# A change to a kernel

A Trainium2 kernel in raw Bass. Each change is traced through the code before it is run; then its result is given, and at the end why.

## The inputs

From the reference program:

~~~python
kernel_name = 'mk_gnn_ffn_d2_gnn_r32_11a4a8'
~~~

The reference program's inputs, by name, type and shape:

~~~text
x: float32 [256, 512]
src: int32 [8448]
dst: int32 [8448]
edge_type_4: int32 [8448]
edge_weight: float32 [8448]
L0_gnn_W: float32 [512, 512]
L0_gnn_b: float32 [512]
L0_gnn_diffusion_weights: float32 [4]
L0_ffn_ln1_g: float32 [512]
L0_ffn_ln1_b: float32 [512]
L0_ffn_Wq: float32 [512, 512]
L0_ffn_bq: float32 [512]
L0_ffn_Wk: float32 [512, 512]
L0_ffn_bk: float32 [512]
L0_ffn_Wv: float32 [512, 512]
L0_ffn_bv: float32 [512]
L0_ffn_Wo: float32 [512, 512]
L0_ffn_bo: float32 [512]
L0_ffn_gate_W: float32 [512, 8]
L0_ffn_gate_b: float32 [8]
L0_ffn_W1: float32 [8, 512, 2048]
L0_ffn_b1: float32 [8, 2048]
L0_ffn_W2: float32 [8, 2048, 512]
L0_ffn_b2: float32 [8, 512]
L1_gnn_W_self: float32 [512, 512]
L1_gnn_b_self: float32 [512]
L1_gnn_W_rel: float32 [4, 512, 512]
L1_gnn_b_rel: float32 [4, 512]
L1_gnn_ln1_g: float32 [512]
L1_gnn_ln1_b: float32 [512]
L1_gnn_ln2_g: float32 [512]
L1_gnn_ln2_b: float32 [512]
L1_gnn_W_ffn1: float32 [512, 1024]
L1_gnn_b_ffn1: float32 [1024]
L1_gnn_W_ffn2: float32 [1024, 512]
L1_gnn_b_ffn2: float32 [512]
L1_ffn_W: float32 [7, 160, 160]
L1_ffn_b: float32 [7, 160]
~~~

## The kernel

This version passes the check below. Parts that the changes do not touch are left out, as marked.

~~~python
from contextlib import ExitStack
import numpy as np
import concourse.bass as bass
from concourse import mybir
ALU = mybir.AluOpType
ACT = mybir.ActivationFunctionType
F32 = mybir.dt.float32
BF16 = mybir.dt.bfloat16
F16 = mybir.dt.float16
I32 = mybir.dt.int32
AX_X = mybir.AxisListType.X
ds = bass.ds
P = 128
N = 256
D = 512
NT = N // P
KD = D // P
H, HD = 8, 64
NE, FF = 8, 2048
NF = FF // P
R = 4
F2 = 2 * D
NF2 = F2 // P
# ... lines 24 to 26 left out
NG = CH // GC
GX = NE - 2
GPE = 3
EARLY = NG - GX * GPE
WD = 32
NW = N // WD
UNROLL = 11
# ... lines 34 to 39 stand in the diff
ROUND = 12582912.0
SLOT = 4096
V_BQ, V_BK, V_BF1, V_GA, V_GB = 0, 4, 8, 16, 22
NV = 28
# ... lines 44 to 47 left out
def build(nc, a):
    with ExitStack() as ctx:
        def sb(name, shape, dt=F32):
            return ctx.enter_context(nc.sbuf_tensor(name, shape, dt))
        def sem(name):
            return ctx.enter_context(nc.semaphore(name))
        ps = ctx.enter_context(nc.psum_tensor("ps", [P, 8, 512], F32))
# ... lines 55 to 57 left out
        xn = sb("xn", [P, NT, D])
        xnT = sb("xnT", [P, KD, N])
        rel = sb("rel", [P, NT, N * R])
        iota = sb("iota", [P, N * R], F16)
        ident = sb("ident", [P, P])
# ... lines 63 to 67 left out
        vec = sb("vec", [P, NV])
# ... lines 69 to 98 left out
        feat = sb("feat", [P, 2, NT, 3])
# ... lines 100 to 102 left out
        def view(base, at, shape, dt=None):
# ... lines 104 to 110 left out
        KW = KD * D
        W0, Wq, Wk, Wv, Wo = (view(pre, i * KW, (KD, D)) for i in range(5))
        s6, s7 = ring[:, 6, :], ring[:, 7, :]
        qT, kT, vR, oR = (view(s6, i * 1024, sh) for i, sh in enumerate(((KD, N), (KD, N), (NT, D), (NT, D))))
        oT = xnT
        B, S, A, M1, Q = (view(s7, i * 512, (NT, N)) for i in range(5))
# ... lines 117 to 121 left out
        sortT = view(pre, NF * N, (KD, 2 * N))
# ... lines 123 to 139 left out
        Wf1 = view(ring[:, 3, :], 0, (KD, F2))
        Wf2 = view(ring[:, 4, :], 0, (NF2, D))
        GWA = view(ring[:, 5, :], 0, (GL, GE))
        GWB = view(ring[:, 5, :], GL * GE, (GL, GE))
        GW0 = ring[0:3, 5, 2 * GL * GE:2 * GL * GE + GE]
        UT = view(pre, 0, (KD, R, N))
        hT = view(pre, NF * N, (NF2, N))
        ghA = pre[:, NF * N + NF2 * N:NF * N + NF2 * N + 4 * N].rearrange("p (l q n) -> p l q n", l=2, q=2)
        ghB = pre[:, NF * N + NF2 * N + 4 * N:NF * N + NF2 * N + 8 * N].rearrange("p (l q n) -> p l q n", l=2, q=2)
        h0T = pre[0:3, NF * N + NF2 * N + 8 * N:NF * N + NF2 * N + 10 * N]
        outrow = view(pre, NF * N, (NT, D))
        x_in, edge_in, w0_in, small_in, rows_in, gate_in = map(sem, ("x_in", "edge_in", "w0_in", "small_in", "rows_in", "gate_in"))
        qkvo_in = [sem(f"w{c}_in") for c in "qkvo"]
# ... lines 153 to 155 left out
        wrel_in, wself_in, wf1_in, wf2_in, gw_in, rowsb_in = map(
# ... lines 157 to 160 left out
        dve_step = sem("dve_step")
# ... lines 162 to 164 left out
        b_ready, bt_done, a_ready, m1_done, m1_ready, m2_done, q2_ready, h_out, h_row, h_scaled, l0_done = map(sem, (
            "b_ready", "bt_done", "a_ready", "m1_done", "m1_ready", "m2_done", "q2_ready", "h_out", "h_row", "h_scaled",
            "l0_done"))
        sum0, mean0, sq0, rstd0 = map(sem, ("sum0", "mean0", "sq0", "rstd0"))
        xn0_ready, xt0_done, xt0_ready = map(sem, ("xn0_ready", "xt0_done", "xt0_ready"))
# ... lines 170 to 182 stand in the diff
            sem, ("o_done", "gate_done", "gate_max", "gate_exp", "route_ready", "cum_done", "cnt_ready", "perm_ready"))
        sort_done, sort_ready, permt_done, permt_ready = map(sem, ("sort_done", "sort_ready", "permt_done", "permt_ready"))
        srcoh_built, relrhs_built, win_done, win_added = map(
            sem, ("srcoh_built", "relrhs_built", "win_done", "win_added"))
        dstf_ready = sem("dstf_ready")
        dstt_done, span_ready, spant_done, win_ready = map(sem, ("dstt_done", "span_ready", "spant_done", "win_ready"))
        group_built, group_done, group_added = map(sem, ("group_built", "group_done", "group_added"))
        deg_done, rel_ready = sem("deg_done"), sem("rel_ready")
        h_done, hid_ready, e2_done, outs_ready = map(sem, ("h_done", "hid_ready", "e2_done", "outs_ready"))
        outst_done, rows_ready, rows_ready_act, l0ffn_done = map(sem, ("outst_done", "rows_ready", "rows_ready_act", "l0ffn_done"))
# ... lines 193 to 201 stand in the diff
        def by_width(eng, n, run):
            with eng.If(n < WIDTHS[0] + 1):
                run(WIDTHS[0])
# ... lines 205 to 208 left out
        def _(sp):
# ... lines 210 to 212 left out
            for n, w in enumerate((Wq, Wk, Wv, Wo)):
                sp.dma_start(w, a["Wqkvo"][n].rearrange("(k p) n -> p k n", p=P)).then_inc(qkvo_in[n], 16)
# ... lines 215 to 225 left out
            sp.wait_ge(ort_done, 2)
            load_slot(0, 6)
            sp.wait_ge(group_done, EARLY)
# ... lines 229 to 247 left out
            sp.dma_start(Wf1, a["W_f1"].rearrange("(k p) n -> p k n", p=P)).then_inc(wf1_in, 16)
# ... lines 249 to 251 left out
            sp.dma_start(GWA, a["GW"].rearrange("l p n -> p l n")).then_inc(gw_in, 16)
            sp.dma_start(GWB, a["GWB"].rearrange("l p n -> p l n")).then_inc(gw_in, 16)
            sp.dma_start(GW0, a["GW0"]).then_inc(gw_in, 16)
# ... lines 255 to 259 left out
        def _(pool):
# ... lines 261 to 267 left out
            nc.gpsimd.tensor_scalar(ln0[:, 1, :], ln0[:, 4, :], 1.0 / D, EPS, ALU.mult, ALU.add).then_inc(pool_step, 1)
# ... lines 269 to 273 left out
            nc.gpsimd.memset(ident[:], 0.0).then_inc(pool_step, 1)
# ... lines 275 to 288 left out
            for t in range(NT):
                nc.gpsimd.memset(rel[:, t, :], 0.0).then_inc(group_added, 1)
# ... lines 291 to 295 left out
            for n in range(NT * 6):
                if n == NT:
                    pool.wait_ge(k_done, 1)
                    nc.gpsimd.memset(sortT[:, :, N:2 * N], 0.0).then_inc(zeroed, 1)
# ... lines 300 to 304 left out
                nc.gpsimd.tensor_scalar(vpe[:, t:t + 1], mv[:, t, 1:2], EPS, None, ALU.add).then_inc(pool_step, 1)
# ... lines 306 to 309 left out
        def _(act):
            act.dma_start(x[:], a["x"].rearrange("(t p) d -> p t d", p=P)).then_inc(x_in, 16)
            act.dma_start(vec[:], a["vec"]).then_inc(small_in, 16)
# ... lines 313 to 317 left out
            for t in range(NT):
                ins = nc.scalar.activation(xn[:, t, :], x[:, t, :], ACT.Identity, accum_out=ln0[:, 3, t:t + 1])
# ... lines 320 to 322 left out
            for t in range(NT):
                ins = nc.scalar.activation(xn[:, t, :], x[:, t, :], ACT.Square, bias=ln0[:, 0, t:t + 1],
# ... lines 325 to 328 left out
            for t in range(NT):
                ins = nc.scalar.activation(xn[:, t, :], x[:, t, :], ACT.Identity, bias=ln0[:, 5, t:t + 1],
# ... lines 331 to 333 left out
            nc.scalar.activation(xnT[:], ps[:, 2:4, :].rearrange("p b (k n) -> p (b k) n", k=2), ACT.Copy).then_inc(xt0_ready, 1)
            act.wait_ge(rows_in, 32)
            for t in range(NT):
                act.wait_ge(h_out, t + 1)
                nc.scalar.activation(hR[:, t, :], ps[:, 4 + t, :], ACT.Copy).then_inc(h_row, 1)
# ... lines 339 to 349 stand in the diff
                                           bias=vec[:, V_BK + j:V_BK + j + 1])
            ins.then_inc(k_ready, 1)
            def exponentials(h):
                act.wait_ge(neg_max, h + 1)
                if h >= 3:
                    act.wait_ge(probt_done, h - 2)
                for t in range(NT):
                    ins = nc.scalar.activation(prob[:, h % 3, t, :], ps[:, h % 3, t * N:(t + 1) * N], ACT.Exp,
                                               bias=sm[:, h % 3, t:t + 1], accum_out=attsum[:, t, h:h + 1])
                ins.then_inc(exp_done, 1)
            exponentials(0)
            exponentials(1)
            for h in range(H):
                if h % 2 == 0:
                    act.wait_ge(probt_done, h + 1)
                    if h >= 2:
                        act.wait_ge(av_done, h - 1)
                    nc.scalar.activation(probT[:, 0], ps[:, 3, :].rearrange("p (u n) -> p u n", u=NT), ACT.Copy)\
# ... lines 368 to 376 stand in the diff
                                           accum_out=sm[:, 6, t:t + 1])
            ins.then_inc(gate_exp, 1)
            nc.scalar.activation(tables[:, 0:1], nhalf[:, 0:1], ACT.Gelu_apprx_tanh)
            act.wait_ge(sort_done, 1)
            nc.scalar.activation(sortT[:, 2:4, 0:N], ps[:, 3, :].rearrange("p (k n) -> p k n", k=2), ACT.Copy)\
                .then_inc(sort_ready_act, 1)
            act.wait_ge(cnt_ready, 1)
            with act.Fori(0, NE // 2) as i:
                for s in range(2):
                    e = 2 * i + s
                    n = act.value_load(cnt[0:1, ds(NE + e, 1)], min_val=0, max_val=N)
                    def gelus(w):
                        act.wait_ge(ebias_in[s], 16 * i + 16)
                        act.wait_ge(e2_done, e + 1)
                        for f in range(NF):
                            act.wait_ge(h_done, e * NF + f + 1)
                            nc.scalar.activation(hidT[:, f, 0:w], ps[:, f % HB, 0:w], ACT.Gelu_apprx_tanh,
                                                 bias=ebias[:, s, f:f + 1]).then_inc(hid_ready, 1)
                    by_width(act, n, gelus)
# ... lines 396 to 412 stand in the diff
            def adj_chunk(c, s, **flags):
                pe.wait_ge(adj_built, c + 1)
# ... lines 415 to 428 stand in the diff
            def project(t):
                for k in range(KD):
                    mm(ps[:, 4 + t, :], xnT[:, k, t * P:(t + 1) * P], W0[:, k, :], start=k == 0, stop=False)
                mm(ps[:, 4 + t, :], ones[0:1, :], b0row, start=False, stop=True).then_inc(h_out, 1)
# ... lines 433 to 437 left out
            for k in range(KD):
                for t in range(NT):
                    at = (k % 2) * N + t * P
                    ins = nc.tensor.transpose(ps[:, 2 + k // 2, at:at + P], xn[:, t, k * P:(k + 1) * P], ident[:])
# ... lines 442 to 450 left out
            for t in range(NT):
                for u in range(NT):
                    ins = nc.tensor.transpose(ps[:, 6, t * N + u * P:t * N + (u + 1) * P], B[:, u, t * P:(t + 1) * P], ident[:])
            ins.then_inc(bt_done, 1)
            project(1)
            for src, bank, ready, done in ((S, 7, a_ready, m1_done), (M1, 6, m1_ready, m2_done)):
                pe.wait_ge(ready, 1)
                for t in range(NT):
                    for m in range(NT):
                        ins = mm(ps[:, bank, t * N:(t + 1) * N], A[:, m, t * P:(t + 1) * P], src[:, m, :],
                                 start=m == 0, stop=m == NT - 1)
                ins.then_inc(done, 1)
            pe.wait_ge(h_row, NT)
            pe.wait_ge(q2_ready, 1)
            for t in range(NT):
                for k in range(NT):
                    ins = mm(ps[:, 2 + t, :], Q[:, k, t * P:(t + 1) * P], hR[:, k, :], start=k == 0, stop=k == NT - 1)
# ... lines 468 to 482 stand in the diff
                    for m in range(2):
                        ins = nc.tensor.transpose(ps[0:1, 7, m * CH:(m + 1) * CH], span[:, m:m + 1], ident[0:CH, 0:CH])
                    ins.then_inc(spant_done, 1)
            def values(t):
                for k in range(KD):
                    ins = mm(ps[:, 6 + t, :], xnT[:, k, t * P:(t + 1) * P], Wv[:, k, :], start=k == 0, stop=k == KD - 1)
                ins.then_inc(v_done, 1)
            def scores(h):
                p0, j = HD * (h % 2), h // 2
                if h >= 3:
                    pe.wait_ge(exp_done, h - 2)
                for t in range(NT):
                    ins = mm(ps[:, h % 3, t * N:(t + 1) * N], qT[p0:p0 + HD, j, t * P:(t + 1) * P], kT[p0:p0 + HD, j, :],
                             start=True, stop=True)
                ins.then_inc(score_done, 1)
            def weighted(h):
                pe.wait_ge(probt_ready[h % 2], h // 2 + 1)
                for t in range(NT):
                    for u in range(NT):
                        ins = mm(ps[:, 6 + t, h * HD:(h + 1) * HD], probT[:, h % 2, u, t * P:(t + 1) * P],
                                 vR[:, u, h * HD:(h + 1) * HD], start=u == 0, stop=u == NT - 1)
                ins.then_inc(av_done, 1)
            pe.wait_ge(qkvo_in[2], 16)
# ... lines 506 to 512 left out
            for h in range(H):
                if h + 2 < H:
                    scores(h + 2)
                pe.wait_ge(exp_done, h + 1)
                if h >= 2:
                    pe.wait_ge(probt_ready[h % 2], h // 2)
                for t in range(NT):
                    for u in range(NT):
                        ins = nc.tensor.transpose(ps[:, 3 + h % 2, u * N + t * P:u * N + (t + 1) * P],
                                                  prob[:, h % 3, t, u * P:(u + 1) * P], ident[:])
                ins.then_inc(probt_done, 1)
                if h == 1:
                    pe.wait_ge(v_ready, 1)
# ... lines 526 to 540 stand in the diff
                        ins = mm(out[:, t * WD * R:(t + 1) * WD * R], sources[:, c, t * P:(t + 1) * P],
                                 weights[:, c, :], start=c == 0, stop=c == GC - 1)
                return ins
            def early_group(g):
# ... lines 545 to 557 stand in the diff
            ins.then_inc(gate_done, 1)
            for g in range(EARLY // 2, EARLY):
                early_group(g)
            pe.wait_ge(route_ready, 1)
            for t in range(NT):
                for u in range(t + 1):
                    mm(ps[:, 5, t * NE:(t + 1) * NE], (trib if u == t else onesb)[:], picks[:, u, 1, :], start=u == 0, stop=False)
                for u in range(NT):
                    mm(ps[:, 5, t * NE:(t + 1) * NE], onesb[:], picks[:, u, 0, :], start=False, stop=u == NT - 1)
            for u in range(NT):
                ins = mm(ps[:, 5, NT * NE:(NT + 2) * NE], onesb[:], picks[:, u].rearrange("p a e -> p (a e)"),
# ... lines 569 to 571 left out
            for j in range(KD):
                for k in range(NT):
                    ins = mm(ps[:, 2 + j // 2, (j % 2) * N:(j % 2 + 1) * N], xn[:, k, j * P:(j + 1) * P], perm[:, k, :],
# ... lines 575 to 577 left out
            ins.then_inc(sort_done, 1)
            pe.wait_ge(sort_ready, 1)
# ... lines 580 to 646 left out
            def back():
                pe.wait_ge(rel_ready, 1)
                for t in range(NT):
                    for u in range(NT):
                        ins = nc.tensor.transpose(ps[:, HB, u * N + t * P:u * N + (t + 1) * P], perm[:, t, u * P:(u + 1) * P],
                                                  ident[:])
# ... lines 653 to 656 left out
            for u in range(NT):
                for j in range(KD):
                    ins = nc.tensor.transpose(ps[:, u, j * P:(j + 1) * P], outsT[:, j, u * P:(u + 1) * P], ident[:])
# ... lines 660 to 662 left out
            for t in range(NT):
                for u in range(NT):
                    if t == 0 and u == 1:
# ... lines 666 to 683 stand in the diff
                for k in range(KD):
                    mm(ps[:, 2 + t, :], xnT[:, k, t * P:(t + 1) * P], Wself[:, k, :], start=False, stop=False)
            pe.wait_ge(wrel_in, 16)
            pe.wait_ge(ut_ready, 2 * KD)
            for t in range(NT):
                for r in range(R):
# ... lines 690 to 741 stand in the diff
            steps = [0]
            def link(ins):
# ... lines 744 to 747 left out
            def measure(src, t):
                link(V.bn_stats(stats[:, t, :], src[:, t, :]))
                norms[0] += 1
                V.bn_aggr(mv[:, t, :], stats[:, t, :]).then_inc(ln_var, 1)
            def normalise(src, t, width=D):
                measure(src, t)
                dve.wait_ge(ln_rstd, norms[0])
                return V.tensor_scalar(xn[:, t, 0:width], src[:, t, 0:width], mv[:, t, 0:1], rstd[:, t:t + 1], ALU.subtract, ALU.mult)
            def normalise_affine(out, t, gain, shift):
                measure(xn, t)
                dve.wait_ge(ln_var, norms[0])
# ... lines 759 to 767 stand in the diff
            dve.wait_ge(dstf_ready, 1)
            link(V.tensor_copy(key[:], edge_i[:, 2, :]))
            link(V.scalar_tensor_tensor(key[:], dstf[:], float(R), key[:], ALU.mult, ALU.add))
# ... lines 771 to 790 left out
            link(V.tensor_reduce(sm[:, 8, :], S, AX_X, ALU.add))
# ... lines 792 to 801 left out
            link(V.scalar_tensor_tensor(Q, M1, misc[:, M_DW + 2:M_DW + 3], Q, ALU.mult, ALU.add))
            dve.wait_ge(m2_done, 1)
            V.scalar_tensor_tensor(Q, ps[:, 6, :].rearrange("p (t n) -> p t n", t=NT), misc[:, M_DW + 3:M_DW + 4], Q,
                                   ALU.mult, ALU.add).then_inc(q2_ready, 1)
            dve.wait_ge(x_in, 16)
            for t in range(NT):
                dve.wait_ge(h_scaled, t + 1)
                dve.wait_ge(l0_done, t + 1)
# ... lines 810 to 816 stand in the diff
            dve.wait_ge(xn_ready, NT)
            dve.wait_ge(xt_done, 2)
            link(V.tensor_tensor(xn[:], xn[:], rowsA[:, RA_BO, :].unsqueeze(1).broadcast_to([P, NT, D]), ALU.add))
            dve.wait_ge(small_in, 48)
            dve.wait_ge(q_done, 1)
            for j in range(KD):
                ins = V.tensor_scalar(qT[:, j, :], ps[:, 2 + j // 2, (j % 2) * N:(j % 2 + 1) * N],
                                      vec[:, V_BQ + j:V_BQ + j + 1], HD ** -0.5, ALU.add, ALU.mult)
            ins.then_inc(q_ready, 1)
            dve.wait_ge(spant_done, 1)
            for m, op in enumerate((ALU.min, ALU.max)):
                link(V.tensor_reduce(winf[:, m, :], ps[0:1, 7, m * CH:(m + 1) * CH].rearrange("p (g c) -> p g c", c=GC), AX_X, op))
# ... lines 829 to 831 left out
            V.tensor_scalar(win[:, 0:NG], winf[:, 0, :], float(R), None, ALU.mult)
# ... lines 833 to 838 left out
            def weights(out, first, col):
                for c in range(GC):
                    ins = V.tensor_scalar(out[:, c, :], iota[:, ds(col, WD * R)], key[:, ds(first + c, 1)],
                                          edge_w[:, ds(first + c, 1)], ALU.is_equal, ALU.mult)
                return ins
            def add_window(bank, col, at=0):
                part = rel[:, :, ds(col, WD * R)]
                return V.tensor_tensor(part, ps[:, bank, at:at + NT * WD * R].rearrange("p (t n) -> p t n", t=NT), part, ALU.add)
# ... lines 847 to 852 left out
            def row_max(h):
                dve.wait_ge(score_done, h + 1)
                link(V.tensor_reduce(sm[:, 4, :], ps[:, h % 3, :].rearrange("p (t n) -> p t n", t=NT), AX_X, ALU.max))
                V.tensor_scalar(sm[:, h % 3, :], sm[:, 4, :], -1.0, None, ALU.mult).then_inc(neg_max, 1)
                dve.wait_ge(neg_max, h + 1)
# ... lines 858 to 860 left out
            V.tensor_tensor(vR, ps[:, 6:8, :], rowsA[:, RA_BV, :].unsqueeze(1).broadcast_to([P, NT, D]), ALU.add).then_inc(v_ready, 1)
            for h in range(H):
                if h + 2 < H:
                    row_max(h + 2)
                if h % 2 == 1:
                    dve.wait_ge(probt_done, h + 1)
                    if h >= 2:
                        dve.wait_ge(av_done, h - 1)
                    V.tensor_copy(probT[:, 1], ps[:, 4, :].rearrange("p (u n) -> p u n", u=NT)).then_inc(probt_ready[1], 1)
            dve.wait_ge(exp_done, H)
            link(V.reciprocal(attsum[:], attsum[:]))
            dve.wait_ge(av_done, H)
# ... lines 873 to 884 stand in the diff
            link(V.tensor_reduce(sm[:, 4, :], g8[:, 0], AX_X, ALU.max))
            V.tensor_scalar(sm[:, 5, :], sm[:, 4, :], -1.0, None, ALU.mult).then_inc(gate_max, 1)
# ... lines 887 to 903 left out
            link(V.tensor_reduce(sm[:, 9, :], g8[:, 3], AX_X, ALU.add))
            for t in range(NT):
                ins = V.tensor_scalar(perm[:, t, :], iota[:, 0:N], sm[:, 9, t:t + 1], None, ALU.is_equal)
            ins.then_inc(perm_ready, 1)
            for g in range(EARLY):
# ... lines 909 to 915 stand in the diff
                    n, b = EARLY + e * GPE + m, (s * GPE + m) % 2
                    sources(srcoh[b], n * GC)
                    weights(relrhs[b], n * GC, window(n)).then_inc(group_built, 1)
                def add(m):
                    n, b = EARLY + e * GPE + m, (s * GPE + m) % 2
# ... lines 921 to 924 left out
                if groups:
                    build(0)
                    for m in range(1, GPE):
                        build(m)
                        add(m - 1)
                    add(GPE - 1)
# ... lines 931 to 962 left out
            with dve.If(wide > 0):
                dve.wait_ge(group_added, NG + NT)
                V.memset(rel[:], 0.0).then_inc(rel_cleared, 1)
                dve.wait_ge(rel_cleared, 1)
                with dve.Fori(0, NG) as g:
                    sources(srcoh[0], g * GC).then_inc(srcoh_built, 1)
                    with dve.Fori(0, NW) as w:
                        weights(relrhs[0], g * GC, w * (WD * R)).then_inc(relrhs_built, 1)
                        dve.wait_ge(win_done, g * NW + w + 1)
                        add_window(HB, w * (WD * R)).then_inc(win_added, 1)
# ... lines 973 to 981 left out
            V.tensor_copy(sorted_rows[:, 0, :], ps[:, 0, :]).then_inc(rows_ready, 1)
            for t in range(NT):
# ... lines 984 to 990 stand in the diff
                V.tensor_copy(UT[:, f, :, c * P:(c + 1) * P], ps[:, 4 + n % 4, :].rearrange("p (d r) -> p r d", r=R))\
                    .then_inc(ut_ready, 1)
            dve.wait_ge(rowsb_in, 32)
            for t in range(NT):
                dve.wait_ge(h1_done, t + 1)
# ... lines 996 to 1002 stand in the diff
            link(V.tensor_tensor(x[:], x[:], rowsB[:, RB_B2, :].unsqueeze(1).broadcast_to([P, NT, D]), ALU.add))
            for t in range(NT):
                dve.wait_ge(f2_done, t + 1)
                link(V.tensor_tensor(xn[:, t, :], ps[:, 2 + t, :], xn[:, t, :], ALU.add))
                link(normalise_affine(x, t, rowsB[:, RB_G2, :], x[:, t, :]))
                link(normalise(x, t, P))
                link(V.scalar_tensor_tensor(nib[:, t], xn[:, t, 64:128].rearrange("p (a b) -> p a b", a=4), 0.5,
# ... lines 1010 to 1012 left out
                link(V.tensor_scalar(nib[:, t, :, 1], nibm[:, t], -1.0, 16.0, ALU.mult, ALU.add))
                for q in range(2):
# ... lines 1015 to 1035 stand in the diff
            link(V.tensor_scalar(res[:], res[:], 15.0, None, ALU.min))
            for q in range(2):
                for t in range(NT):
                    link(V.tensor_scalar(oh16[:, q * NT + t, :], iota[:, 0:16], res[:, q, t:t + 1], m2[:, t:t + 1],
                                         ALU.is_equal, ALU.mult))
            for q in range(2):
                for t in range(NT):
                    o = outrow[:, t, P + 16 * q:P + 16 * (q + 1)]
                    ins = V.tensor_tensor(o, o, oh16[:, q * NT + t, :], ALU.add)
            ins.then_inc(out_ready, 1)
def kernel(**inputs):
# ... lines 1047 to 1052 left out
    def columns(v):
        return v.reshape(-1, P).T
# ... lines 1055 to 1094 left out
~~~

## The check

Each version is built for the chip and then run in the instruction-level simulator with its race detector on. The run must end, and the outputs must be finite and agree with the reference within bounds. A version can fail by a data race, a semaphore race, a deadlock, NaN or inf, wrong values, a read of memory that it has not written, or a refusal by the build. The simulator fills memory that was never written with NaN and refuses most reads of bytes that still belong to an earlier tile.

## Change 1, to the kernel above

~~~diff
--- before.py
+++ after.py
@@ -34,6 +34,7 @@
 WIDTHS = (128, 256)
 GE, GL = 160, 7
 GA, GB = P, GE - P
+LAG = 3
 OPCODE = 27
 RESULT = 2
 EPS = 1e-5
@@ -170,13 +171,11 @@
         zeroed = sem("zeroed")
         rel_cleared = sem("rel_cleared")
         xn_ready = sem("xn_ready")
-        xt_done = sem("xt_done")
-        xt_ready, xt_ready_act = sem("xt_ready"), sem("xt_ready_act")
+        xt_done, xt_ready = sem("xt_done"), sem("xt_ready")
         q_done, k_done, v_done = sem("q_done"), sem("k_done"), sem("v_done")
         q_ready, k_ready, v_ready = sem("q_ready"), sem("k_ready"), sem("v_ready")
-        score_done, neg_max, exp_done, probt_done, av_done, or_ready, ort_done, ot_ready, ot_ready_act = map(
-            sem, ("score_done", "neg_max", "exp_done", "probt_done", "av_done", "or_ready", "ort_done", "ot_ready",
-                  "ot_ready_act"))
+        score_done, neg_max, exp_done, probt_done, av_done, or_ready, ort_done, ot_ready = map(
+            sem, ("score_done", "neg_max", "exp_done", "probt_done", "av_done", "or_ready", "ort_done", "ot_ready"))
         probt_ready = [sem("probt_even_ready"), sem("probt_odd_ready")]
         sort_ready_act = sem("sort_ready_act")
         o_done, gate_done, gate_max, gate_exp, route_ready, cum_done, cnt_ready, perm_ready = map(
@@ -193,9 +192,8 @@
         u_done, ut_ready, h1_done = sem("u_done"), sem("ut_ready"), sem("h1_done")
         f1_done, f1_ready, f2_done = sem("f1_done"), sem("f1_ready"), sem("f2_done")
         feat_ready, feat_done, h0_ready = sem("feat_ready"), sem("feat_done"), sem("h0_ready")
-        ga_done = [sem(f"ga{q}_done") for q in range(2)]
-        gact_ready = [sem(f"gact{q}_ready") for q in range(2)]
-        gdve_ready = [sem(f"gdve{q}_ready") for q in range(2)]
+        layer_done = [sem(f"layer_tile{t}_done") for t in range(NT)]
+        units_ready = [sem(f"units_tile{t}_ready") for t in range(NT)]
         g_done = sem("g_done")
         out_ready = sem("out_ready")
         HB = 2
@@ -339,11 +337,12 @@
                 act.wait_ge(h_row, t + 1)
                 nc.scalar.activation(xn[:, t, :], hR[:, t, :], ACT.Copy, scale=misc[:, M_DW:M_DW + 1]).then_inc(h_scaled, 1)
             act.wait_ge(small_in, 48)
-            def columns(bank, n):
-                act.wait_ge(xt_done, 2 * n + 2)
-                nc.scalar.activation(xnT[:, 2:4, :], ps[:, bank + 1, :].rearrange("p (k n) -> p k n", k=2), ACT.Copy)\
-                    .then_inc(xt_ready_act, 1)
-            columns(0, 0)
+            def columns(dst, bank, t, transposed, count, ready):
+                act.wait_ge(transposed, count)
+                nc.scalar.activation(dst[:, :, t * P:(t + 1) * P], ps[:, bank + t, :].rearrange("p (k n) -> p k n", k=KD),
+                                     ACT.Copy).then_inc(ready, 1)
+            for t in range(NT):
+                columns(xnT, 0, t, xt_done, t + 1, xt_ready)
             act.wait_ge(k_done, 1)
             for j in range(KD):
                 ins = nc.scalar.activation(kT[:, j, :], ps[:, 4 + j // 2, (j % 2) * N:(j % 2 + 1) * N], ACT.Identity,
@@ -368,9 +367,10 @@
                         .then_inc(probt_ready[0], 1)
                 if h + 2 < H:
                     exponentials(h + 2)
-            act.wait_ge(ort_done, 2)
-            nc.scalar.activation(oT[:, 2:4, :], ps[:, 1, :].rearrange("p (k n) -> p k n", k=2), ACT.Copy).then_inc(ot_ready_act, 1)
-            columns(2, 1)
+            for t in range(NT):
+                columns(oT, 0, t, ort_done, t + 1, ot_ready)
+            for t in range(NT):
+                columns(xnT, 2, t, xt_done, NT + t + 1, xt_ready)
             act.wait_ge(gate_max, 1)
             for t in range(NT):
                 ins = nc.scalar.activation(g8[:, 1, t, :], g8[:, 0, t, :], ACT.Exp, bias=sm[:, 5, t:t + 1],
@@ -396,17 +396,24 @@
             act.wait_ge(outst_done, NT)
             nc.scalar.activation(sorted_rows[:, 1, :], ps[:, 1, :], ACT.Copy).then_inc(rows_ready_act, 1)
             nc.scalar.activation(tables[:, 1:2], nhalf[:, 0:1], ACT.Gelu)
-            columns(0, 2)
-            columns(0, 3)
-            for f in range(NF2):
-                act.wait_ge(f1_done, f + 1)
-                nc.scalar.activation(hT[:, f, :], ps[:, 4 + f % 4, 0:N], ACT.Gelu,
+            for t in range(NT):
+                columns(xnT, 0, t, xt_done, NT * 2 + t + 1, xt_ready)
+            columns(xnT, 0, 0, xt_done, NT * 3 + 1, xt_ready)
+            for n in range(NT * NF2):
+                t, f = divmod(n, NF2)
+                if n == NF2 - 2:
+                    columns(xnT, 0, 1, xt_done, NT * 3 + 2, xt_ready)
+                act.wait_ge(f1_done, n + 1)
+                nc.scalar.activation(hT[:, f, t * P:(t + 1) * P], ps[:, 4 + n % 4, 0:P], ACT.Gelu,
                                      bias=vec[:, V_BF1 + f:V_BF1 + f + 1]).then_inc(f1_ready, 1)
+            act.wait_ge(feat_done, 1)
+            nc.scalar.activation(h0T[:, 0:N], ps[0:3, 4, 0:N], ACT.Copy).then_inc(h0_ready, 1)
             for l in range(GL - 1):
-                for q in range(2):
-                    act.wait_ge(ga_done[q], l + 1)
-                    nc.scalar.activation(ghA[:, l % 2, q, :], ps[:, 2 * q, 0:N], ACT.Relu,
-                                         bias=vec[:, V_GA + l:V_GA + l + 1]).then_inc(gact_ready[q], 1)
+                act.wait_ge(layer_done[0], l + 1)
+                nc.scalar.activation(ghA[:, l % 2, 0, :], ps[:, 0, 0:N], ACT.Relu,
+                                     bias=vec[:, V_GA + l:V_GA + l + 1]).then_inc(units_ready[0], 1)
+                nc.scalar.activation(ghB[0:GB, l % 2, 0, :], ps[0:GB, 1, 0:N], ACT.Relu,
+                                     bias=vec[0:GB, V_GB + l:V_GB + l + 1]).then_inc(units_ready[0], 1)
         @block.tensor
         def _(pe):
             mm = nc.tensor.matmul
@@ -415,14 +422,11 @@
                 for t in range(NT):
                     ins = mm(ps[:, t, 0:N], onehot[:, s, 0, t * P:(t + 1) * P], onehot[:, s, 1, :], **flags)
                 ins.then_inc(adj_used, 1)
-            def transposes(bank, src, n, ready, done):
-                for t in range(NT):
-                    pe.wait_ge(ready, NT * n + t + 1)
-                    for k in range(KD):
-                        at = (k % 2) * N + t * P
-                        ins = nc.tensor.transpose(ps[:, bank + k // 2, at:at + P], src[:, t, k * P:(k + 1) * P], ident[:])
-                        if t == NT - 1 and k % 2 == 1:
-                            ins.then_inc(done, 1)
+            def transposes(bank, src, t, ready, count, done):
+                pe.wait_ge(ready, count)
+                for k in range(KD):
+                    ins = nc.tensor.transpose(ps[:, bank + t, k * P:(k + 1) * P], src[:, t, k * P:(k + 1) * P], ident[:])
+                ins.then_inc(done, 1)
             def adj_turn(first, start=False, stop=False):
                 for s in range(UNROLL):
                     adj_chunk(first + s, s, start=start and s == 0, stop=stop and s == UNROLL - 1)
@@ -468,15 +472,22 @@
                 ins.then_inc(l0_done, 1)
             pe.wait_ge(dstf_ready, 1)
             nc.tensor.transpose(ps[0:CH, 6, 0:P], dstf[:], ident[:]).then_inc(dstt_done, 1)
-            transposes(0, xn, 0, xn_ready, xt_done)
-            pe.wait_ge(xt_ready, 1)
-            pe.wait_ge(xt_ready_act, 1)
+            def project_columns(w, bank, at, size):
+                for j in range(KD):
+                    for k in range(KD):
+                        to = (j % 2) * N + at
+                        ins = mm(ps[:, bank + j // 2, to:to + size], w[:, k, j * P:(j + 1) * P],
+                                 xnT[:, k, at:at + size], start=k == 0, stop=k == KD - 1)
+                return ins
             for n, (w, bank, done) in enumerate(((Wq, 2, q_done), (Wk, 4, k_done))):
                 pe.wait_ge(qkvo_in[n], 16)
-                for j in range(KD):
-                    for k in range(KD):
-                        ins = mm(ps[:, bank + j // 2, (j % 2) * N:(j % 2 + 1) * N], w[:, k, j * P:(j + 1) * P],
-                                 xnT[:, k, :], start=k == 0, stop=k == KD - 1)
+                if n == 0:
+                    for t in range(NT):
+                        transposes(0, xn, t, xn_ready, t + 1, xt_done)
+                        pe.wait_ge(xt_ready, t + 1)
+                        ins = project_columns(w, bank, t * P, P)
+                else:
+                    ins = project_columns(w, bank, 0, N)
                 ins.then_inc(done, 1)
                 if n == 0:
                     pe.wait_ge(span_ready, 1)
@@ -526,15 +537,14 @@
                 if h >= 1:
                     weighted(h - 1)
             weighted(H - 1)
-            transposes(0, oR, 0, or_ready, ort_done)
             pe.wait_ge(qkvo_in[3], 16)
-            pe.wait_ge(ot_ready, 1)
-            pe.wait_ge(ot_ready_act, 1)
-            for t in range(NT):
+            for t in range(NT):
+                transposes(0, oR, t, or_ready, t + 1, ort_done)
+            for t in range(NT):
+                pe.wait_ge(ot_ready, t + 1)
                 for k in range(KD):
                     ins = mm(ps[:, 4 + t, :], oT[:, k, t * P:(t + 1) * P], Wo[:, k, :], start=k == 0, stop=k == KD - 1)
                 ins.then_inc(o_done, 1)
-            pe.wait_ge(xn_ready, 3)
             def group_window(out, sources, weights):
                 for t in range(NT):
                     for c in range(GC):
@@ -545,13 +555,14 @@
                 pe.wait_ge(group_built, g + 1)
                 at = g % 2 * N
                 group_window(ps[:, 6 + g // 2, at:at + N], early_srcoh[g], early_relrhs[g]).then_inc(group_done, 1)
-            for g in range(EARLY // 2):
-                early_group(g)
-            transposes(2, xn, 1, xn_ready, xt_done)
-            pe.wait_ge(xt_ready, 2)
-            pe.wait_ge(xt_ready_act, 2)
             pe.wait_ge(gate_in, 16)
-            for t in range(NT):
+            early_group(0)
+            transposes(2, xn, 0, xn_ready, NT + 1, xt_done)
+            early_group(1)
+            for t in range(NT):
+                if t == 1:
+                    transposes(2, xn, t, xn_ready, NT + 2, xt_done)
+                pe.wait_ge(xt_ready, NT + t + 1)
                 for k in range(KD):
                     ins = mm(ps[:, 4, t * NE:(t + 1) * NE], xnT[:, k, t * P:(t + 1) * P], gatew[:, k, :],
                              start=k == 0, stop=k == KD - 1)
@@ -666,18 +677,24 @@
                         pe.wait_ge(rows_ready_act, 1)
                     ins = mm(ps[:, 2 + t, :], permT[:, u, t * P:(t + 1) * P], sorted_rows[:, u, :], start=u == 0, stop=u == NT - 1)
                 ins.then_inc(l0ffn_done, 1)
-            transposes(0, xn, 2, xn_ready, xt_done)
+            def neighbours(n, u, **flags):
+                f, c = divmod(n, 2)
+                return mm(ps[:, 4 + n % 4, :], xn[:, u, f * P:(f + 1) * P], rel[:, u, c * 512:(c + 1) * 512], **flags)
             pe.wait_ge(rel_ready, 1)
-            for n in range(2 * KD):
-                f, c = divmod(n, 2)
-                if n >= 4:
-                    pe.wait_ge(ut_ready, n - 3)
+            for u in range(NT):
+                pe.wait_ge(xn_ready, NT * 2 + u + 1)
+                for n in range(4):
+                    ins = neighbours(n, u, start=u == 0, stop=u == NT - 1)
+                    if u == NT - 1:
+                        ins.then_inc(u_done, 1)
+            for n in range(4, 2 * KD):
+                pe.wait_ge(ut_ready, n - 3)
                 for u in range(NT):
-                    ins = mm(ps[:, 4 + n % 4, :], xn[:, u, f * P:(f + 1) * P], rel[:, u, c * 512:(c + 1) * 512],
-                             start=u == 0, stop=u == NT - 1)
+                    ins = neighbours(n, u, start=u == 0, stop=u == NT - 1)
                 ins.then_inc(u_done, 1)
-            pe.wait_ge(xt_ready, 3)
-            pe.wait_ge(xt_ready_act, 3)
+            for t in range(NT):
+                transposes(0, xn, t, xn_ready, NT * 2 + t + 1, xt_done)
+            pe.wait_ge(xt_ready, NT * 3)
             pe.wait_ge(wself_in, 16)
             for t in range(NT):
                 mm(ps[:, 2 + t, :], rsum5[:, t * P:(t + 1) * P], biasR, start=True, stop=False)
@@ -690,52 +707,64 @@
                     for k in range(KD):
                         ins = mm(ps[:, 2 + t, :], UT[:, k, r, t * P:(t + 1) * P], Wrel[:, r, k, :],
                                  start=False, stop=r == R - 1 and k == KD - 1)
+                    if t == 1 and r == R - 2:
+                        transposes(0, xn, 0, xn_ready, NT * 3 + 1, xt_done)
                 ins.then_inc(h1_done, 1)
-            transposes(0, xn, 3, xn_ready, xt_done)
-            pe.wait_ge(xt_ready, 4)
-            pe.wait_ge(xt_ready_act, 4)
             pe.wait_ge(wf1_in, 16)
-            for f in range(NF2):
-                if f >= 4:
-                    pe.wait_ge(f1_ready, f - 3)
+            for n in range(NT * NF2):
+                t, f = divmod(n, NF2)
+                if n == NF2 - 2:
+                    transposes(0, xn, 1, xn_ready, NT * 3 + 2, xt_done)
+                if f == 0:
+                    pe.wait_ge(xt_ready, NT * 3 + t + 1)
+                if n >= 4:
+                    pe.wait_ge(f1_ready, n - 3)
                 for k in range(KD):
-                    ins = mm(ps[:, 4 + f % 4, 0:N], Wf1[:, k, f * P:(f + 1) * P], xnT[:, k, :], start=k == 0, stop=k == KD - 1)
+                    ins = mm(ps[:, 4 + n % 4, 0:P], Wf1[:, k, f * P:(f + 1) * P], xnT[:, k, t * P:(t + 1) * P],
+                             start=k == 0, stop=k == KD - 1)
                 ins.then_inc(f1_done, 1)
             pe.wait_ge(wf2_in, 16)
-            pe.wait_ge(f1_ready, NF2)
             for t in range(NT):
                 for f in range(NF2):
+                    if t == 0:
+                        pe.wait_ge(f1_ready, NF2 + f + 1)
                     ins = mm(ps[:, 2 + t, :], hT[:, f, t * P:(t + 1) * P], Wf2[:, f, :], start=f == 0, stop=f == NF2 - 1)
                 ins.then_inc(f2_done, 1)
-            for t in range(NT):
+            def features(t):
                 pe.wait_ge(feat_ready, t + 1)
                 for q in range(2):
-                    ins = nc.tensor.transpose(ps[0:3, 4, q * N + t * P:q * N + (t + 1) * P], feat[:, q, t, :], ident[:])
-            ins.then_inc(feat_done, 1)
-            pe.wait_ge(h0_ready, 1)
+                    at = t * N + q * P
+                    ins = nc.tensor.transpose(ps[0:3, 4, at:at + P], feat[:, q, t, :], ident[:])
+                ins.then_inc(feat_done, 1)
+            def layer(l, t):
+                if l == 0:
+                    pe.wait_ge(h0_ready, t + 1)
+                    mm(ps[:, 2 * t, 0:N], GW0[:, 0:GA], h0T[:, t * N:(t + 1) * N], start=True, stop=True)
+                    mm(ps[0:GB, 2 * t + 1, 0:N], GW0[:, GA:GE], h0T[:, t * N:(t + 1) * N], start=True, stop=True)\
+                        .then_inc(layer_done[t], 1)
+                    return
+                pe.wait_ge(units_ready[t], 2 * l)
+                hA, hB = ghA[:, (l - 1) % 2, t, :], ghB[:, (l - 1) % 2, t, :]
+                if l < GL - 1:
+                    mm(ps[:, 2 * t, 0:N], GWA[:, l, 0:GA], hA, start=True, stop=False)
+                    mm(ps[:, 2 * t, 0:N], GWB[:, l, 0:GA], hB, start=False, stop=True)
+                    mm(ps[0:GB, 2 * t + 1, 0:N], GWA[:, l, GA:GE], hA, start=True, stop=False)
+                    mm(ps[0:GB, 2 * t + 1, 0:N], GWB[:, l, GA:GE], hB, start=False, stop=True).then_inc(layer_done[t], 1)
+                else:
+                    for q in range(2):
+                        o = ps[:, 5, q * NT + t:q * NT + t + 1]
+                        mm(o, hA[:, q * P:(q + 1) * P], GWA[:, l, RESULT:RESULT + 1], start=True, stop=False)
+                        ins = mm(o, hB[:, q * P:(q + 1) * P], GWB[:, l, RESULT:RESULT + 1], start=False, stop=True)
+                    ins.then_inc(g_done, 1)
             pe.wait_ge(gw_in, 48)
-            for q in range(2):
-                mm(ps[:, 2 * q, 0:N], GW0[:, 0:GA], h0T[:, q * N:(q + 1) * N], start=True, stop=True)
-                mm(ps[0:GB, 2 * q + 1, 0:N], GW0[:, GA:GE], h0T[:, q * N:(q + 1) * N], start=True, stop=True)\
-                    .then_inc(ga_done[q], 1)
-            for l in range(1, GL - 1):
-                for q in range(2):
-                    pe.wait_ge(gact_ready[q], l)
-                    pe.wait_ge(gdve_ready[q], l)
-                    hA, hB = ghA[:, (l - 1) % 2, q, :], ghB[:, (l - 1) % 2, q, :]
-                    mm(ps[:, 2 * q, 0:N], GWA[:, l, 0:GA], hA, start=True, stop=False)
-                    mm(ps[:, 2 * q, 0:N], GWB[:, l, 0:GA], hB, start=False, stop=True)
-                    mm(ps[0:GB, 2 * q + 1, 0:N], GWA[:, l, GA:GE], hA, start=True, stop=False)
-                    mm(ps[0:GB, 2 * q + 1, 0:N], GWB[:, l, GA:GE], hB, start=False, stop=True).then_inc(ga_done[q], 1)
-            l = GL - 1
-            for q in range(2):
-                pe.wait_ge(gact_ready[q], l)
-                pe.wait_ge(gdve_ready[q], l)
-                for t in range(NT):
-                    o = ps[:, 5, q * NT + t:q * NT + t + 1]
-                    mm(o, ghA[:, (l - 1) % 2, q, t * P:(t + 1) * P], GWA[:, l, RESULT:RESULT + 1], start=True, stop=False)
-                    ins = mm(o, ghB[:, (l - 1) % 2, q, t * P:(t + 1) * P], GWB[:, l, RESULT:RESULT + 1], start=False, stop=True)
-            ins.then_inc(g_done, 1)
+            features(0)
+            for l in range(GL + LAG):
+                if l < GL:
+                    layer(l, 0)
+                if l == LAG:
+                    features(1)
+                if l >= LAG:
+                    layer(l - LAG, 1)
         @block.vector
         def _(dve):
             V = nc.vector
@@ -759,9 +788,6 @@
                 link(V.scalar_tensor_tensor(xn[:, t, :], xn[:, t, :], mv[:, t, 0:1], gain, ALU.subtract, ALU.mult))
                 dve.wait_ge(ln_rstd, norms[0])
                 return V.scalar_tensor_tensor(out[:, t, :], xn[:, t, :], rstd[:, t:t + 1], shift, ALU.mult, ALU.add)
-            def columns(dst, bank, transposed, count, ready):
-                dve.wait_ge(transposed, count)
-                V.tensor_copy(dst[:, 0:2, 0:N], ps[:, bank, :].rearrange("p (k n) -> p k n", k=2)).then_inc(ready, 1)
             dve.wait_ge(edge_in, 32)
             link(V.tensor_copy(srcf[:], edge_i[:, 0, :]))
             V.tensor_copy(dstf[:], edge_i[:, 1, :]).then_inc(dstf_ready, 1)
@@ -810,7 +836,6 @@
                 link(V.scalar_tensor_tensor(xn[:, t, :], ps[:, 2 + t, :], sm[:, 9, t:t + 1], xn[:, t, :], ALU.mult, ALU.add))
                 link(V.scalar_tensor_tensor(x[:, t, :], xn[:, t, :], 0.0, x[:, t, :], ALU.max, ALU.add))
                 normalise(x, t).then_inc(xn_ready, 1)
-            columns(xnT, 0, xt_done, 1, xt_ready)
             dve.wait_ge(dstt_done, 1)
             V.tensor_reduce(span[:, 0:1], ps[0:CH, 6, 0:P], AX_X, ALU.min)
             V.tensor_reduce(span[:, 1:2], ps[0:CH, 6, 0:P], AX_X, ALU.max).then_inc(span_ready, 1)
@@ -873,12 +898,10 @@
             for t in range(NT):
                 V.tensor_tensor(oR[:, t, :].rearrange("p (h d) -> p h d", h=H), ps[:, 6 + t, :].rearrange("p (h d) -> p h d", h=H),
                                 attsum[:, t, :].unsqueeze(2).broadcast_to([P, H, HD]), ALU.mult).then_inc(or_ready, 1)
-            columns(oT, 0, ort_done, 1, ot_ready)
             for t in range(NT):
                 dve.wait_ge(o_done, t + 1)
                 link(V.tensor_tensor(xn[:, t, :], ps[:, 4 + t, :], xn[:, t, :], ALU.add))
                 normalise_affine(xn, t, rowsA[:, RA_G, :], rowsA[:, RA_B, :]).then_inc(xn_ready, 1)
-            columns(xnT, 2, xt_done, 3, xt_ready)
             dve.wait_ge(gate_done, 1)
             link(V.tensor_tensor(g8[:, 0], ps[:, 4, 0:NT * NE].rearrange("p (t e) -> p t e", t=NT),
                                  misc[:, M_GATE:M_GATE + NE].unsqueeze(1).broadcast_to([P, NT, NE]), ALU.add))
@@ -909,7 +932,8 @@
                 dve.wait_ge(group_done, g + 1)
                 dve.wait_ge(group_added, g + NT)
                 add_window(6 + g // 2, early_windows[g], g % 2 * N).then_inc(group_added, 1)
-            columns(sortT, 2, sort_done, 1, sort_ready)
+            dve.wait_ge(sort_done, 1)
+            V.tensor_copy(sortT[:, 0:2, 0:N], ps[:, 2, :].rearrange("p (k n) -> p k n", k=2)).then_inc(sort_ready, 1)
             def expert(i, s, groups, between=None):
                 e = 2 * i + s
                 def build(m):
@@ -984,7 +1008,6 @@
                 dve.wait_ge(l0ffn_done, t + 1)
                 link(V.scalar_tensor_tensor(x[:, t, :], ps[:, 2 + t, :], sm[:, 7, t:t + 1], x[:, t, :], ALU.mult, ALU.add))
                 normalise(x, t).then_inc(xn_ready, 1)
-            columns(xnT, 0, xt_done, 5, xt_ready)
             for n in range(2 * KD):
                 f, c = divmod(n, 2)
                 dve.wait_ge(u_done, n + 1)
@@ -996,7 +1019,6 @@
                 link(V.tensor_tensor(xn[:, t, :], ps[:, 2 + t, :], xn[:, t, :], ALU.add))
                 normalise_affine(xn, t, rowsB[:, RB_G1, :], rowsB[:, RB_B1, :]).then_inc(xn_ready, 1)
             link(V.memset(ghB, 0.0))
-            columns(xnT, 0, xt_done, 7, xt_ready)
             dve.wait_ge(xn_ready, NT * 4)
             dve.wait_ge(xt_done, 8)
             link(V.tensor_tensor(xn[:], xn[:], rowF2.unsqueeze(1).broadcast_to([P, NT, D]), ALU.add))
@@ -1015,21 +1037,22 @@
                     V.tensor_tensor(feat[:, q, t, 0:2], nib[:, t, q::2, 0], nib[:, t, q::2, 1], ALU.mult)
                     ins = V.tensor_copy(feat[:, q, t, 2:3], xn[:, t, 2 + OPCODE:3 + OPCODE])
                 ins.then_inc(feat_ready, 1)
+            dve.wait_ge(feat_done, NT)
+            V.tensor_copy(h0T[:, N:2 * N], ps[0:3, 4, N:2 * N]).then_inc(h0_ready, 1)
             link(V.tensor_scalar(m2[:], xn[:, :, 0], 0.5, None, ALU.is_ge))
             link(V.tensor_scalar(sm[:, 0, :], xn[:, :, 1], 0.5, 2.0, ALU.is_ge, ALU.mult))
             link(V.tensor_tensor(m2[:], m2[:], sm[:, 0, :], ALU.mult))
-            dve.wait_ge(feat_done, 1)
-            V.tensor_copy(h0T, ps[0:3, 4, :]).then_inc(h0_ready, 1)
             for t in range(NT):
                 ins = V.tensor_scalar(xn[:, t, P:D], x[:, t, P:D], mv[:, t, 0:1], rstd[:, t:t + 1], ALU.subtract, ALU.mult)
             link(ins)
             link(V.tensor_tensor(outrow, x[:], xn[:], ALU.add))
             for l in range(GL - 1):
-                for q in range(2):
-                    dve.wait_ge(ga_done[q], l + 1)
-                    V.tensor_scalar(ghB[0:GB, l % 2, q, :], ps[0:GB, 2 * q + 1, 0:N], vec[0:GB, V_GB + l:V_GB + l + 1], 0.0,
-                                    ALU.add, ALU.max).then_inc(gdve_ready[q], 1)
-            dve.wait_ge(g_done, 1)
+                dve.wait_ge(layer_done[1], l + 1)
+                V.tensor_scalar(ghA[:, l % 2, 1, :], ps[:, 2, 0:N], vec[:, V_GA + l:V_GA + l + 1], 0.0,
+                                ALU.add, ALU.max).then_inc(units_ready[1], 1)
+                V.tensor_scalar(ghB[0:GB, l % 2, 1, :], ps[0:GB, 3, 0:N], vec[0:GB, V_GB + l:V_GB + l + 1], 0.0,
+                                ALU.add, ALU.max).then_inc(units_ready[1], 1)
+            dve.wait_ge(g_done, NT)
             link(V.tensor_scalar(res[:], ps[:, 5, 0:2 * NT].rearrange("p (q t) -> p q t", q=2), misc[:, M_B6:M_B6 + 1], ROUND,
                                  ALU.add, ALU.add))
             link(V.tensor_scalar(res[:], res[:], -ROUND, 0.0, ALU.add, ALU.max))
~~~

### Trace

1. Hunks in order.
 - `LAG = 3`; the `_act` twins of `xt_ready` and `ot_ready` go; `layer_done[t]`, `units_ready[t]` replace `ga_done`, `gact_ready`, `gdve_ready`.
 - ACT: `columns` now copies one row tile `t` from bank `bank + t` into `dst[:, :, t*P:(t+1)*P]`, for xnT and oT; FFN Gelu per tile; h0T half and gate-net tile 0.
 - PE: `transposes` per tile, into one bank; `project_columns` for Q per tile (banks 2, 3), K whole (banks 4, 5); O projection; early groups and gate; neighbours over banks 4 to 7; Wf1 per tile; features and layers staggered by LAG.
 - DVE: `columns` removed everywhere, sortT copy written inline, second h0T half, gate-net tile 1, `g_done` raised to NT.

2. Semaphore totals. Old `transposes` gave two `xt_done` per phase (k = 1 and k = 3 of the last tile); new gives one per tile, also two. DVE's `xt_done, 2` and `xt_done, 8`, and SP's `ort_done, 2`, keep their meaning of both tiles transposed. `xt_ready` now comes from ACT alone: 2, 4, 6, 8 after the four phases, against PE waits `t + 1`, `NT + t + 1`, `NT * 3`, `NT * 3 + t + 1`. All agree.

3. Phase 0 on PE, first trip. With n = 0, w = Wq, bank = 2: `pe.wait_ge(qkvo_in[n], 16)`, then t = 0: `transposes(0, xn, t, xn_ready, t + 1, xt_done)` waits `xn_ready >= 1`, writes bank 0, raises `xt_done` to 1. ACT copies bank 0 to `xnT[:, :, 0:128]` and raises `xt_ready` to 1. PE passes `pe.wait_ge(xt_ready, t + 1)` and runs `project_columns(w, 2, 0, 128)`. For j = 0, 1 that writes bank 2 at columns 0 and 256; for j = 2, 3 it writes `ps[:, 3, 0:128]` and `ps[:, 3, 256:384]`.

4. Question: who still needs bank 3 then? The layer-0 product was written as `ps[:, 2 + t, :]` by `mm(ps[:, 2 + t, :], Q[...], hR[...])`, so bank 3 holds row tile 1. The reader is DVE: for each t, `dve.wait_ge(h_scaled, t + 1)`, `dve.wait_ge(l0_done, t + 1)`, then `link(V.scalar_tensor_tensor(xn[:, t, :], ps[:, 2 + t, :], sm[:, 9, t:t + 1], xn[:, t, :], ...))`, the x update, and `normalise(x, t).then_inc(xn_ready, 1)`.
 The increment to 1 ends trip t = 0. The read of `ps[:, 3, :]` belongs to trip t = 1, after that increment. Thus `xn_ready >= 1` says bank 2 was read and says nothing about bank 3.

5. Can another wait order the pair? Between `l0_done` and the Q matmuls PE waits on `dstf_ready` (raised at DVE's start), `qkvo_in[0]` (a DMA), `xn_ready >= 1` and `xt_ready >= 1`. ACT's step for `xt_ready` waits only on `xt_done >= 1`; its earlier `h_row`, `h_scaled` and `small_in` work does not depend on DVE's second trip. No edge runs from DVE's read of bank 3 to PE's write of bank 3. In the old code the transposes of both tiles waited `xn_ready` to 2 before any Q matmul, which was the closing line; splitting Q by row tile removed it, since each Q tile spreads over both banks.
 The accesses cover the same bytes: columns 0:128 of bank 3 on all partitions. The Trainium skill's PSUM page also makes a TensorE write beside a VectorE access of one bank and quadrant a collision that the chip does not arbitrate. This is an unordered write after read.

6. Is it likely to be harmless in time? DVE goes directly to the read after raising `xn_ready`, while PE does four transposes and waits for ACT's copy first, and j = 0, 1 matmuls precede bank 3. The values may well survive a run, but a detector of ordering needs no actual overlap. This favours a race report over wrong values.

7. The t = 1 trip waits `xn_ready >= 2`, so its writes are ordered after both reads. K in banks 4, 5 follows that as well.

8. O phase: oR tiles go to banks 0 and 1, whose scores were read by `exp_done` H. O projections write banks 4, 5 in full per tile, bank 4's probT having been read under the `probt_ready` waits of `weighted(H - 1)`. oT aliases xnT; ACT's later xnT copy waits `xt_done >= 3`, raised by a transpose after both O projections, and the tensor-engine page states that matmuls complete in order. Closed.

9. Gate phase: tile 0 transposes to bank 2, tile 1 to bank 3, read by ACT before `xt_ready` 4, which PE awaits before sorting into those banks. Order on PE is early group 0, transpose, early group 1, gate; DVE raises `xn_ready` 3 after `o_done` 1, already given. No cycle shows in the printed lines.

10. Neighbours: u = 0 opens four groups in four separate banks 4 to 7, u = 1 closes them, so no flag clears another's bits. Later n waits `ut_ready` n - 3, one bank each.

11. FFN: PE transposes tile 1 at n = 6, ACT copies it at n = 6 after six Gelus; PE needs `f1_ready` 3 there, available. At n = 15 PE needs 12. F2 waits reach `f1_ready` 16. The tile-0 transpose inside the Wrel loop waits `xn_ready` 7, which needs `h1_done` 1, issued in trip t = 0. No deadlock.

12. Gate net: features(0) fills bank 4 columns 0:256, ACT copies under `feat_done` 1; features(1) comes after `layer(3, 0)`, which needed `units_ready[0]` 6, thus after that copy. DVE's `h0_ready` increment needs `feat_done` 2, later than PE's first `h0_ready` wait. Tile 0 uses banks 0, 1 and tile 1 banks 2, 3; `units_ready[t]` rises by 2 per layer from one engine, matching `2 * l`. Closed.

13. Forecast: the one open fault is steps 4 and 5, present on every schedule as an unordered pair: PE's Q tile 0 into bank 3 against DVE's read of layer-0 tile 1 there. It comes early in the run, and the race detector should report it before any output is compared.

Verdict before the run: it fails with a data race (chance of passing: 4 in 100).

### Result

The version failed with a data race.

~~~text
PsumBankConflict: PSUM bank conflict (core 0): PE WRITE(ps) and the earlier DVE READ(ps) both use PSUM bank 3, partitions 0-31, and nothing orders them: the earlier instruction is DVE instruction #155 and engine PE is only synchronized with DVE instructions through #154.
Prior Instruction I-3909 : DVE TensorScalarPtr wait:S[l0_done]>=2 out=[dt.float32@xn_set+512:[[1024, 128], [1, 512]]] in=[dt.float32@ps_set+1536:[[4096, 128], [1, 512]], dt.float32@sm_set+19:[[24, 128], [1, 1]], dt.float32@xn_set+512:[[1024, 128], [1, 512]]] op0=AluOpType.mult reverse0=False op1=AluOpType.add reverse1=False apply_transpose=False is_tensor_scalar_addr=False is_scalar_tensor_tensor=True is_tensor_tensor_scan=False negate_second_output=False  update:S[dve_step]++1
Current Instruction I-1024 :  PE Matmult out=[dt.float32@ps_set+1536:[[4096, 128], [1, 128]]] in=[dt.float32@xnT_set:[[1024, 128], [1, 128]], dt.float32@pre_set+2304:[[10240, 128], [1, 128]]] start_tensor_calc=True stop_tensor_calc=False tile_size=(128, 128) tile_position=(0, 0) 
~~~

## Trying a fix

Steps 4 and 5 found it. I-1024 is Q tile 0 at j = 2, writing ps offset 1536, bank 3; I-3909, DVE #155, is the trip t = 1 read after `l0_done` 2. PE knows DVE only through #154, hence `xn_ready` 1.

~~~diff
--- before.py
+++ after.py
@@ -475,4 +475,6 @@
             def project_columns(w, bank, at, size):
                 for j in range(KD):
+                    if j == 2:
+                        pe.wait_ge(xn_ready, NT)
                     for k in range(KD):
                         to = (j % 2) * N + at
~~~

With `xn_ready` at 2, DVE's bank 3 read precedes the j = 2 write; j = 0, 1 still need only tile 0. DVE's second trip needs `l0_done` 2 and `h_scaled` 2, both independent of Q, so no cycle forms. For tile 1 and K the wait already holds. The remaining risk is a later fault hidden by this one; the printed FFN, gate-net and semaphore orders recount cleanly, but left-out lines limit certainty. Chance of passing: 84 in 100.

The patched version passed the check.

The run confirms that ordering j = 2 after `xn_ready` 2 cures the fault, and that no later one was hidden, as far as this check sees; the patched version was not run on a chip. The patch gives up some overlap: the second half of Q tile 0 now also waits for DVE's normalising of tile 1. The transposes and ACT's copy stay split by tile.

## Why change 1 failed

The deciding rule, from the message and the Trainium skill's PSUM page, is that two engines sharing a bank and quadrant must be ordered. Before the change, the transposes of both tiles took `xn_ready` to 2 ahead of the first Q matmul, which covered both banks. That page says overlap on a chip raises an error and gives wrong data; whether these accesses would overlap there was not run.

The trace in hindsight. The forecast before the first run was right. Steps 4 and 5 decided it, and both hold.

Step 6's remark that the values may well survive was not tested: the run shows only the missing order. The patched version keeps the later staging of steps 8 to 12 and passed, so the check found no fault there.

To carry over. When a matmul stage is split, list for each part every PSUM bank and quadrant that its outputs touch, and check that the waits before that part cover every earlier access, read or write, of another engine to each. Here tile 0 of Q spanned two banks, while the semaphore count covered only one.
